# A change to a kernel

A Trainium2 kernel in raw Bass. Each change is traced through the code before it is run; then its result is given, and at the end why.

## The inputs

The reference program's inputs, by name, type and shape:

~~~text
x: float32 [8, 256, 128]
ctx_1024: float32 [8, 512, 128]
g_xattn: float32 [1]
g_ffn: float32 [1]
L0_xattn_ln_gamma: float32 [128]
L0_xattn_ln_beta: float32 [128]
L0_xattn_w_q: float32 [128, 1024]
L0_xattn_w_kv: float32 [128, 2048]
L0_xattn_w_out: float32 [1024, 128]
L0_xattn_b_out: float32 [128]
L0_xattn_gate: float32 [1]
L0_ffn_gate_w: float32 [128, 8]
L0_ffn_w1: float32 [8, 128, 512]
L0_ffn_w2: float32 [8, 512, 128]
~~~

## The kernel

This version passes the check below. Parts that the changes do not touch are left out, as marked.

~~~python
from contextlib import ExitStack
import concourse.bass as bass
from concourse import mybir
F32 = mybir.dt.float32
F32R = mybir.dt.float32r
F16 = mybir.dt.float16
BF16 = mybir.dt.bfloat16
U32 = mybir.dt.uint32
ALU = mybir.AluOpType
ACT = mybir.ActivationFunctionType
AX = mybir.AxisListType
P = 128
def gated_block(nc, x, ctx_1024, g_xattn, g_ffn, ln_gamma, ln_beta, w_q, w_kv, w_out, b_out, gate,
                gate_w, w1, w2, out):
    B, SQ, D = x.shape
    SK = ctx_1024.shape[1]
    INNER = w_q.shape[1]
    DH = 64
    H = INNER // DH
    PAIRS = H // 2
    QT = SQ // P
    KT = SK // P
    TT = B * QT
    E, _, F = w1.shape
    FT = F // P
    CAP = 160
    SLOTS = E * CAP
    ST_TILES = SLOTS // P
    SCALE = float(DH) ** -0.5
    EPS = 1e-5
    KQ = SK + SQ
    BQ, BK, AK, AQ = 0, SQ, KQ, KQ + SK
    STW = 2 * KQ
    H_QLO, H_KHI, H_QHI, H_KLO, H_QHI2 = 0, SQ, SQ + SK, 2 * SQ + SK, 2 * KQ
    HLW = 2 * KQ + SQ
    LIFT = 0.875
    BUFS = 4
    DROPPED = 4096.0
    xe_dram = nc.dram_tensor("expert_rows_in", (SLOTS, D), F32).ap()
    ye_dram = nc.dram_tensor("expert_rows_out", (SLOTS, D), F32).ap()
    with ExitStack() as ctx:
        def sb(name, shape, dt):
            return ctx.enter_context(nc.sbuf_tensor(name, shape, dt))
        def pb(name, shape, dt=F32):
            return ctx.enter_context(nc.psum_tensor(name, shape, dt))
        def sem(name):
            return ctx.enter_context(nc.semaphore(name))
# ... lines 48 to 54 left out
        w_lo = sb("w_lo", [P, 3 * INNER], F32R)
        wo = sb("wo", [P, PAIRS, D], F32)
        bo = sb("bo", [1, D], F32)
        ones1 = sb("ones1", [1, P], F32)
        X1 = sb("X1", [P, TT, D], F32)
        ctx_raw = sb("ctx_raw", [P, KT, D], F32)
        cT_hi = sb("cT_hi", [P, SK], F32R)
        cT_lo = sb("cT_lo", [P, SK], F32R)
        HL = sb("HL", [P, 2, HLW], F32R)
        ST = sb("ST", [P, BUFS, 2, STW], F32R)
        VH = sb("VH", [P, KT, H, DH + 2], F16)
        VL = sb("VL", [P, KT, H, DH], F16)
        P32 = sb("P32", [P, 2, KT * SQ], F32)
        PARTS = sb("PARTS", [P, 2, 2, 2, KT * SQ], F16)
        PHI, PLO = PARTS[:, 0], PARTS[:, 1]
        parts32 = PARTS[:].rearrange("p a b h n -> p (a b h n)").bitcast(F32)
        wraw = parts32[:, 0:3 * INNER]
        MX = sb("MX", [P, 2, 2, QT], F32)
        MROW = sb("MROW", [2, 2, 2, SQ], F32R)
        rden = sb("rden", [P, 2, 2 * QT], F32)
        O = sb("O", [P, QT, INNER], F32)
        OT = sb("OT", [P, QT * PAIRS, P], F32)
# ... lines 77 to 98 left out
        with ExitStack() as early:
            xT_hi = early.enter_context(nc.sbuf_tensor("xT_hi", [P, TT * P], F32R))
            xT_lo = early.enter_context(nc.sbuf_tensor("xT_lo", [P, TT * P], F32R))
# ... lines 102 to 159 left out
        v_hi_done = sem("v_hi_done")
        v_lo_done = sem("v_lo_done")
        pv_done = sem("pv_done")
        rden_done = sem("rden_done")
        norm_done = sem("norm_done")
        ot_psum = sem("ot_psum")
        ot_done = sem("ot_done")
        proj_psum = sem("proj_psum")
# ... lines 168 to 192 left out
        gathered = sem("gathered")
        final_done = sem("final_done")
        out_done = sem("out_done")
        x_t = x.rearrange("b (t p) d -> p (b t) d", p=P)
        out_t = out.rearrange("b (t p) d -> p (b t) d", p=P)
        ctx_t = ctx_1024.rearrange("b (t p) d -> b p t d", p=P)
        def slots(b):
            for hp in range(PAIRS):
                yield b * PAIRS + hp, hp
        def is_last(b):
            return isinstance(b, int) and b == B - 1
        def is_first(b):
            return isinstance(b, int) and b == 0
        def each_batch(eng, body):
            body(0)
            with eng.Fori(1, B - 1) as b:
                body(b)
            body(B - 1)
        def stack_value(b, hp):
            return b * (64 * PAIRS // BUFS) + 64 * (hp // BUFS + 1)
        def mrow_value(b, hp):
            return b * (32 * PAIRS // 2) + 32 * (hp // 2 + 1)
        def next_pair(b, hp, k):
            return (b, hp + k) if hp + k < PAIRS else (b + 1, hp + k - PAIRS)
        block = ctx.enter_context(nc.Block())
        @block.sync
        def _(sp):
            sp.dma_start(X1[:], x_t).then_inc(x_in, 16)
            sp.dma_start(ctx_raw[:], ctx_t[0]).then_inc(ctx_in, 16)
            sp.dma_start(wraw[:, 0:INNER], w_q).then_inc(w_in, 16)
            sp.dma_start(wraw[:, INNER:3 * INNER], w_kv).then_inc(w_in, 16)
            sp.dma_start(gamma[:], ln_gamma.rearrange("(p o) -> p o", o=1)).then_inc(small_in, 16)
# ... lines 225 to 227 left out
            sp.dma_start(bo[:], b_out.rearrange("(o n) -> o n", o=1)).then_inc(wo_in, 16)
            sp.dma_start(wo[:], w_out.rearrange("(c p) n -> p c n", p=P)).then_inc(wo_in, 16)
            sp.dma_start(gw[:], gate_w).then_inc(exp_w_in, 16)
            sp.dma_start(w1s[:], w1.rearrange("e d f -> d e f")).then_inc(exp_w_in, 16)
            sp.wait_ge(zeros_done, 1)
            sp.dma_start(xe_dram.rearrange("(p t) d -> p (t d)", p=P), zeros[:, 0:SLOTS]).then_inc(zeros_out, 16)
            def stacks(b, hp):
                j = b * PAIRS + hp
                buf, par = hp % BUFS, hp % 2
                sp.wait_ge(kq_lo_done, 2 * j + 2)
                sp.wait_ge(kq_hi_done, 2 * j + 2)
                if not (is_first(b) and hp < BUFS):
                    sp.wait_ge(score_psum, 4 * j - 4 * (BUFS - 1))
                for h in range(2):
                    parts = HL[64 * h:64 * h + 64, par, :].bitcast(F32)
                    both = bass.AP(parts.tensor, parts.offset, [parts.ap[0], [SQ, 2], [1, KQ]])
                    sp.dma_start(ST[0:64, buf, h, :].bitcast(F32).rearrange("p (g n) -> p g n", g=2), both)\
                      .then_inc(stack_in[buf], 16)
                    sp.dma_start(ST[64:128, buf, h, AK:STW].bitcast(F32), parts[:, H_KLO:H_KLO + KQ])\
                      .then_inc(stack_in[buf], 16)
            def max_rows(b, hp):
                j = b * PAIRS + hp
                buf, par = hp % BUFS, hp % 2
                sp.wait_ge(mrow_lo_done, j + 1)
                for r in range(2):
                    dst = ST[64 + r:65 + r, buf, :, BQ:BK]
                    sp.dma_start(dst.bitcast(F32), MROW[:, par, r, :].bitcast(F32)).then_inc(mrow_in[par], 16)
            sp.wait_ge(stack_consts, 4)
            stacks(0, 0)
            stacks(0, 1)
            max_rows(0, 0)
            def batch(b):
                for j, hp in slots(b):
                    if hp == 0 and not is_last(b):
                        sp.wait_ge(ctxt_psum, b + 1)
                        sp.dma_start(ctx_raw[:], ctx_t[b + 1]).then_inc(ctx_in, 16)
                    if not (is_last(b) and hp + 2 >= PAIRS):
                        stacks(*next_pair(b, hp, 2))
                    if not (is_last(b) and hp + 1 >= PAIRS):
                        max_rows(*next_pair(b, hp, 1))
            each_batch(sp, batch)
            sp.wait_ge(kq_psum, B * PAIRS)
            sp.dma_start(w2s[:], w2.rearrange("e (c p) d -> p e c d", p=P)).then_inc(w2_in, 16)
            sp.wait_ge(scattered, 16 * TT)
            sp.dma_start(xe, xe_dram.rearrange("(t p) d -> p t d", p=P)).then_inc(xe_in, 16)
            sp.wait_ge(yrow_done, 3)
            sp.dma_start(ye_dram.rearrange("(t p) d -> p t d", p=P), yrows).then_inc(ye_out, 16)
            sp.wait_ge(final_done, TT)
            sp.dma_start(out_t, X1[:]).then_inc(out_done, 16)
            sp.wait_ge(out_done, 16)
        @block.gpsimd
        def _(pool):
# ... lines 280 to 295 left out
            def batch(b):
                for j, hp in slots(b):
                    for h in range(2):
                        par = hp % 2
                        pool.wait_ge(exp_done, 4 * j + 2 * h + 2)
                        pool.wait_ge(phi0_done if h == 0 else phi1_done, j + 1)
                        if not (is_first(b) and hp < 2):
                            pool.wait_ge(pv_done, 2 * j - 4 + h + 1)
                        pool.tensor_tensor(PLO[:, par, h, :], P32[:, h, :], PHI[:, par, h, :],
                                           ALU.subtract).then_inc(plo_done, 1)
# ... lines 306 to 313 left out
            for t in range(TT):
                pool.indirect_dma_start(out=xe_dram, out_offset=bass.IndirectOffsetOnAxis(slot[:, t:t + 1], 0),
                                        in_=tok[:, t, :], in_offset=None, bounds_check=SLOTS - 1,
                                        oob_is_err=False).then_inc(scattered, 16)
            pool.wait_ge(ye_out, 16)
            pool.wait_ge(fetch_zero, 1)
            for t in range(TT):
                pool.indirect_dma_start(out=fetched[:, t, :], out_offset=None, in_=ye_dram,
                                        in_offset=bass.IndirectOffsetOnAxis(slot[:, t:t + 1], 0),
                                        bounds_check=SLOTS - 1, oob_is_err=False).then_inc(gathered, 16)
        @block.scalar
        def _(act):
# ... lines 326 to 340 left out
            def ctxt_hi(b):
                act.wait_ge(ctxt_psum, b + 1)
                act.activation(cT_hi[:], psX[:], ACT.Copy).then_inc(ctxt_hi_done, 1)
            def kq_hi(b, hp):
                j = b * PAIRS + hp
                act.wait_ge(kq_psum, j + 1)
                if not (is_first(b) and hp < 2):
                    pb_, php = (b, hp - 2) if hp >= 2 else (b - 1, hp - 2 + PAIRS)
                    act.wait_ge(stack_in[php % BUFS], stack_value(pb_, php))
                act.activation(HL[:, hp % 2, H_KHI:H_KHI + KQ], psKQ[:, 0:KQ], ACT.Copy).then_inc(kq_hi_done, 1)
                act.activation(HL[:, hp % 2, H_QHI2:H_QHI2 + SQ], psKQ[:, SK:KQ], ACT.Copy).then_inc(kq_hi_done, 1)
            def v_hi(b, half, kt):
                n = b * 2 * KT + half * KT + kt
                act.wait_ge(v_psum, n + 1)
                act.activation(VH[:, kt, 8 * half:8 * half + 8, 0:DH],
                               psX[:].rearrange("p (h d) -> p h d", d=DH), ACT.Copy).then_inc(v_hi_done, 1)
            def ot_copy(b, i):
                act.wait_ge(ot_psum, b * 4 + i + 1)
                if not (is_first(b)):
                    act.wait_ge(proj_psum, b)
                act.activation(OT[:, 4 * i:4 * i + 4, :], psX[:].rearrange("p (t c) -> p t c", c=P),
                               ACT.Copy).then_inc(ot_done, 1)
            def exps(j, c, first_pairs):
                h = c // 2
                act.wait_ge(score_psum, 4 * j + c + 1)
                if not (first_pairs):
                    act.wait_ge(plo_done, 2 * j - 2 + h + 1)
                act.activation(P32[:, h, 512 * (c % 2):512 * (c % 2) + 512], psS[c % 2][:], ACT.Exp,
                               scale=SCALE).then_inc(exp_done, 1)
            ctxt_hi(0)
            kq_hi(0, 0)
            kq_hi(0, 1)
            for kt in range(KT):
                v_hi(0, 0, kt)
            act.wait_ge(xt_lo_done, TT // 4)
            def batch(b):
                for j, hp in slots(b):
                    start = is_first(b) and hp == 0
                    exps(j, 0, start)
                    exps(j, 1, start)
                    exps(j, 2, start)
                    if not (is_last(b) and hp + 2 >= PAIRS):
                        kq_hi(*next_pair(b, hp, 2))
                    exps(j, 3, start)
                    act.wait_ge(exp_done, 4 * j + 4)
                    if not (is_first(b) and hp < 2):
                        act.wait_ge(pv_done, 2 * j - 2)
                    act.activation(PHI[:, hp % 2, 1, :], P32[:, 1, :], ACT.Copy).then_inc(phi1_done, 1)
                    if hp == 1 and not is_first(b):
                        for i in range(4):
                            ot_copy(b - 1, i)
                    if hp in (3, 4):
                        for kt in (2 * hp - 6, 2 * hp - 5):
                            v_hi(b, 1, kt)
                    if hp == 5 and not is_last(b):
                        ctxt_hi(b + 1)
                    if hp in (6, 7) and not is_last(b):
                        for kt in (2 * hp - 12, 2 * hp - 11):
                            v_hi(b + 1, 0, kt)
            each_batch(act, batch)
            for i in range(4):
                ot_copy(B - 1, i)
            for i in range(TT // 4):
                act.wait_ge(tokt_psum, i + 1)
                act.activation(tT[:, 512 * i:512 * i + 512], psS[i % 2][:], ACT.Copy).then_inc(tokt_done, 1)
            act.wait_ge(route, 2)
            act.activation(lexp[:], cand[:], ACT.Exp).then_inc(lexp_done, 1)
            for i in range(3):
# ... lines 409 to 419 left out
        def _(dve):
# ... lines 421 to 423 left out
            dve.memset(hot_padded[:, 0:TT, :], 0.0).then_inc(stack_consts, 1)
            def normalise(n, dst):
                for t in range(TT):
                    dve.bn_stats(stats[:, t, :], X1[:, t, :]).then_inc(stats_done, 1)
                for t in range(TT):
                    dve.wait_ge(stats_done, TT * n + t + 1)
                    dve.bn_aggr(mv[:, t, :], stats[:, t, :]).then_inc(mv_done, 1)
                dve.wait_ge(mv_done, TT * n + TT)
            dve.wait_ge(x_in, 16)
            normalise(0, None)
            dve.tensor_scalar(vv[:], mv[:, :, 1], 1.0 + EPS, EPS * EPS, ALU.mult, ALU.add).then_inc(vv_done, 1)
            dve.wait_ge(rstd_done, 1)
            for t in range(TT):
                dve.tensor_scalar(OT[:, t, :], X1[:, t, :], mv[:, t, 0:1], rstd[:, t:t + 1], ALU.subtract,
                                  ALU.mult).then_inc(xn_done, 1)
            for c in range(3):
# ... lines 440 to 449 left out
            def ctxt_lo(b):
                dve.wait_ge(ctxt_hi_done, b + 1)
                dve.tensor_tensor(cT_lo[:], psX[:], cT_hi[:].bitcast(F32), ALU.subtract).then_inc(ctxt_lo_done, 1)
            def kq_lo(b, hp):
                j = b * PAIRS + hp
                dve.wait_ge(kq_hi_done, 2 * j + 2)
                hl = HL[:, hp % 2, :]
                dve.tensor_tensor(hl[:, H_KLO:H_KLO + SK], psKQ[:, 0:SK],
                                  hl[:, H_KHI:H_KHI + SK].bitcast(F32), ALU.subtract).then_inc(kq_lo_done, 1)
                dve.tensor_tensor(hl[:, H_QLO:H_QLO + SQ], psKQ[:, SK:KQ],
                                  hl[:, H_QHI:H_QHI + SQ].bitcast(F32), ALU.subtract).then_inc(kq_lo_done, 1)
            def v_lo(b, half, kt):
                n = b * 2 * KT + half * KT + kt
                dve.wait_ge(v_hi_done, n + 1)
                dve.tensor_tensor(VL[:, kt, 8 * half:8 * half + 8, :], psX[:].rearrange("p (h d) -> p h d", d=DH),
                                  VH[:, kt, 8 * half:8 * half + 8, 0:DH], ALU.subtract).then_inc(v_lo_done, 1)
            def row_max(b, hp, h):
                j = b * PAIRS + hp
                dve.wait_ge(smax_psum, 2 * j + h + 1)
                if not (is_first(b) and hp < 2):
                    dve.wait_ge(mt_psum, j - 1)
                dve.tensor_reduce(MX[:, hp % 2, h, :], psM[:], AX.X, ALU.max).then_inc(max_done, 1)
            def max_row(b, hp):
                j = b * PAIRS + hp
                par = hp % 2
                dve.wait_ge(mt_psum, j + 1)
                if not (is_first(b) and hp < 2):
                    pb_, php = (b, hp - 2) if hp >= 2 else (b - 1, hp - 2 + PAIRS)
                    dve.wait_ge(mrow_in[par], mrow_value(pb_, php))
                dve.tensor_scalar(MROW[:, par, 0, :], psX[0:2, 0:SQ], -1.0, None, ALU.mult).then_inc(mrow_hi_done, 1)
                dve.wait_ge(mrow_hi_done, j + 1)
                dve.scalar_tensor_tensor(out=MROW[:, par, 1, :], in0=psX[0:2, 0:SQ], scalar=-1.0,
                                         in1=MROW[:, par, 0, :].bitcast(F32), op0=ALU.mult, op1=ALU.subtract)\
                   .then_inc(mrow_lo_done, 1)
            def normalise_heads(b, hp, start_of_all):
                j = b * PAIRS + hp
                sums = psO[:, 0:2 * QT * (DH + 1)].rearrange("p (g d) -> p g d", d=DH + 1)
                dve.wait_ge(pv_done, 2 * j + 2)
                dve.reciprocal(rden[:, hp % 2, :], sums[:, :, DH]).then_inc(rden_done, 1)
                dve.wait_ge(rden_done, j + 1)
                if hp == 0 and not start_of_all:
                    dve.wait_ge(ot_psum, b * 4)
                if start_of_all:
                    dve.wait_ge(zeros_out, 16)
                o = O[:, :, P * hp:P * hp + P].rearrange("p q (h d) -> p h q d", h=2)
                dve.tensor_tensor(o, sums[:, :, 0:DH].rearrange("p (h q) d -> p h q d", h=2),
                                  rden[:, hp % 2, :].rearrange("p (h q) -> p h q", h=2).unsqueeze(3)
                                  .to_broadcast([P, 2, QT, DH]), ALU.mult).then_inc(norm_done, 1)
            def add_attention(b):
                dve.wait_ge(proj_psum, b + 1)
                xs = X1[:, bass.ds(b * QT, QT), :]
                dve.scalar_tensor_tensor(out=xs, in0=psX[:, 0:QT * D].rearrange("p (q d) -> p q d", q=QT),
                                         scalar=gscale[:, 0:1], in1=xs, op0=ALU.mult, op1=ALU.add).then_inc(x1_done, 1)
            ctxt_lo(0)
            kq_lo(0, 0)
            kq_lo(0, 1)
            for kt in range(KT):
                v_lo(0, 0, kt)
            row_max(0, 0, 0)
            row_max(0, 0, 1)
            max_row(0, 0)
            dve.wait_ge(gscale_done, 1)
            def batch(b):
                for j, hp in slots(b):
                    more1 = not (is_last(b) and hp + 1 >= PAIRS)
                    if more1:
                        row_max(*next_pair(b, hp, 1), 0)
                        row_max(*next_pair(b, hp, 1), 1)
                    dve.wait_ge(exp_done, 4 * j + 2)
                    if not (is_first(b) and hp < 2):
                        dve.wait_ge(pv_done, 2 * j - 3)
                    dve.tensor_copy(PHI[:, hp % 2, 0, :], P32[:, 0, :]).then_inc(phi0_done, 1)
                    if not (is_last(b) and hp + 2 >= PAIRS):
                        kq_lo(*next_pair(b, hp, 2))
                    if more1:
                        max_row(*next_pair(b, hp, 1))
                    if not (is_first(b) and hp == 0):
                        pb_, php = (b, hp - 1) if hp >= 1 else (b - 1, PAIRS - 1)
                        normalise_heads(pb_, php, is_first(b) and hp == 1)
                    if hp == 2 and not is_first(b):
                        add_attention(b - 1)
                    if hp in (3, 4):
                        for kt in (2 * hp - 6, 2 * hp - 5):
                            v_lo(b, 1, kt)
                    if hp == 5 and not is_last(b):
                        ctxt_lo(b + 1)
                    if hp in (6, 7) and not is_last(b):
                        for kt in (2 * hp - 12, 2 * hp - 11):
                            v_lo(b + 1, 0, kt)
            each_batch(dve, batch)
            normalise_heads(B - 1, PAIRS - 1, False)
            add_attention(B - 1)
            dve.wait_ge(x1_done, B)
            normalise(1, None)
            dve.tensor_scalar(vv[:], mv[:, :, 1], EPS, None, ALU.add).then_inc(vv_done, 1)
            dve.wait_ge(rstd_done, 2)
            for t in range(TT):
                dve.tensor_scalar(tok[:, t, :], X1[:, t, :], mv[:, t, 0:1], rstd[:, t:t + 1], ALU.subtract,
                                  ALU.mult).then_inc(tok_done, 1)
            def wide(a):
                return a.unsqueeze(2).to_broadcast([P, TT, E])
            step = [0]
            def then(ins):
                step[0] += 1
                ins.then_inc(route, 1)
                dve.wait_ge(route, step[0])
# ... lines 556 to 566 left out
            then(dve.reciprocal(prob[:], lmax[:]))
            then(dve.tensor_scalar(prob[:], prob[:], tgates[:, 2:3], None, ALU.mult))
            dve.wait_ge(pos_psum, 1)
            then(dve.tensor_tensor(pose[:], psO[:, 0:TT * E].rearrange("p (t e) -> p t e", e=E), hot, ALU.mult))
# ... lines 571 to 588 left out
        def _(pe):
            def matmul3(dst, hi_l, lo_l, hi_r, lo_r):
                pe.matmul(dst, hi_l, hi_r, start=True, stop=False)
                pe.matmul(dst, hi_l, lo_r, start=False, stop=False)
                return pe.matmul(dst, lo_l, hi_r, start=False, stop=True)
            x_free = [None]
            def wait_x(free_when):
                if x_free[0]:
                    pe.wait_ge(*x_free[0])
                x_free[0] = free_when
            def ctx_transposes(b):
                pe.wait_ge(ctx_in, 16 * b + 16)
                wait_x((ctxt_lo_done, b + 1))
                for kt in range(KT):
                    last = pe.transpose(psX[:, P * kt:P * kt + P], ctx_raw[:, kt, :], ident[:])
                last.then_inc(ctxt_psum, 1)
            def kq_project(b, hp):
                j = b * PAIRS + hp
                if not (is_first(b) and hp == 0):
                    pe.wait_ge(kq_lo_done, 2 * j)
                if hp == 0:
                    pe.wait_ge(ctxt_lo_done, b + 1)
                k_cols = slice(INNER + P * hp, INNER + P * hp + P)
                q_cols = slice(P * hp, P * hp + P)
                xs = bass.ds(b * SQ, SQ)
                matmul3(psKQ[:, 0:SK], w_hi[:, k_cols], w_lo[:, k_cols], cT_hi[:], cT_lo[:])
                matmul3(psKQ[:, SK:KQ], w_hi[:, q_cols], w_lo[:, q_cols], xT_hi[:, xs], xT_lo[:, xs])\
                    .then_inc(kq_psum, 1)
            def v_project(b, half, kt):
                wait_x((v_lo_done, b * 2 * KT + half * KT + kt + 1))
                pe.wait_ge(ctxt_lo_done, b + 1)
                cs = slice(P * kt, P * kt + P)
                ws = slice(2 * INNER + 512 * half, 2 * INNER + 512 * half + 512)
                matmul3(psX[:], cT_hi[:, cs], cT_lo[:, cs], w_hi[:, ws], w_lo[:, ws]).then_inc(v_psum, 1)
            def max_scores(b, hp, h):
                j = b * PAIRS + hp
                buf = hp % BUFS
                if h == 0:
                    pe.wait_ge(stack_in[buf], stack_value(b, hp))
                if not (is_first(b) and hp == 0 and h == 0):
                    pe.wait_ge(max_done, 2 * j + h)
                for qt in range(QT):
                    last = pe.matmul(psM[:, qt, :], ST[:, buf, h, AQ + P * qt:AQ + P * qt + P],
                                     ST[:, buf, h, AK:AQ], start=True, stop=True)
                last.then_inc(smax_psum, 1)
            def max_transpose(b, hp):
                j = b * PAIRS + hp
                pe.wait_ge(max_done, 2 * j + 2)
                wait_x((mrow_lo_done, j + 1))
                for qt in range(QT):
                    last = pe.transpose(psX[0:2, P * qt:P * qt + P], MX[:, hp % 2, :, qt], ident[:])
                last.then_inc(mt_psum, 1)
            def scores(b, hp, c):
                j = b * PAIRS + hp
                buf, h = hp % BUFS, c // 2
                if c == 0:
                    pe.wait_ge(mrow_in[hp % 2], mrow_value(b, hp))
                if not (is_first(b) and hp == 0 and c < 2):
                    pe.wait_ge(exp_done, 4 * j + c - 1)
                for i in range(2):
                    kt = 2 * (c % 2) + i
                    dst = psS[c % 2][:, SQ * i:SQ * i + SQ]
                    pe.matmul(dst, ST[:, buf, h, AK + P * kt:AK + P * kt + P], ST[:, buf, h, AQ:STW], start=True, stop=False)
                    last = pe.matmul(dst, ST[:, buf, h, BK + P * kt:BK + P * kt + P], ST[:, buf, h, BQ:BK],
                                     start=False, stop=True)
                last.then_inc(score_psum, 1)
            def values(b, hp, h):
                j = b * PAIRS + hp
                par, head = hp % 2, 2 * hp + h
                pe.wait_ge(plo_done, 2 * j + h + 1)
                if h == 0:
                    if not (is_first(b) and hp == 0):
                        pe.wait_ge(norm_done, j)
                    if hp % 4 == 0:
                        pe.wait_ge(v_lo_done, b * 2 * KT + KT * (hp // 4 + 1))
                for qt in range(QT):
                    g = (h * QT + qt) * (DH + 1)
                    for kt in range(KT):
                        cs = slice(SQ * kt + P * qt, SQ * kt + P * qt + P)
                        phi, plo = PHI[:, par, h, cs], PLO[:, par, h, cs]
                        first_, last_ = kt == 0, kt == KT - 1
                        pe.matmul(psO[:, g:g + DH + 1], phi, VH[:, kt, head, 0:DH + 1], start=first_, stop=False)
                        pe.matmul(psO[:, g:g + DH], phi, VL[:, kt, head, :], start=False, stop=False)
                        last = pe.matmul(psO[:, g:g + DH + 1], plo, VH[:, kt, head, 0:DH + 1], start=False,
                                         stop=last_)
                last.then_inc(pv_done, 1)
            def o_transposes(b, i):
                wait_x((ot_done, b * 4 + i + 1))
                if i == 0:
                    pe.wait_ge(norm_done, b * PAIRS + PAIRS)
                for n in range(4):
                    qt, pair = divmod(4 * i + n, PAIRS)
                    last = pe.transpose(psX[:, P * n:P * n + P], O[:, qt, P * pair:P * pair + P], ident[:])
                last.then_inc(ot_psum, 1)
            def project(b):
                wait_x((x1_done, b + 1))
                pe.wait_ge(ot_done, b * 4 + 4)
                for qt in range(QT):
                    dst = psX[:, D * qt:D * qt + D]
                    pe.matmul(dst, ones1[:], bo[:], start=True, stop=False)
                    for pair in range(PAIRS):
                        last = pe.matmul(dst, OT[:, qt * PAIRS + pair, :], wo[:, pair, :], start=False,
                                         stop=(pair == PAIRS - 1))
                last.then_inc(proj_psum, 1)
            pe.wait_ge(ident_ready, 1)
            for i in range(TT // 4):
                wait_x((xt_f32, i + 1))
                for n in range(4):
                    pe.wait_ge(xn_done, 4 * i + n + 1)
                    last = pe.transpose(psX[:, P * n:P * n + P], OT[:, 4 * i + n, :], ident[:])
                last.then_inc(xt_psum, 1)
            ctx_transposes(0)
            pe.wait_ge(w_lo_done, 3)
            pe.wait_ge(xt_lo_done, TT // 4)
            kq_project(0, 0)
            kq_project(0, 1)
            pe.wait_ge(stack_consts, 4)
            for kt in range(KT):
                v_project(0, 0, kt)
            max_scores(0, 0, 0)
            max_scores(0, 0, 1)
            max_transpose(0, 0)
            pe.wait_ge(wo_in, 32)
            def batch(b):
                if not is_first(b):
                    x_free[0] = (v_lo_done, b * 2 * KT + KT)
                for j, hp in slots(b):
                    more1 = not (is_last(b) and hp + 1 >= PAIRS)
                    more2 = not (is_last(b) and hp + 2 >= PAIRS)
                    older = not (is_first(b) and hp == 0)
                    prev = (b, hp - 1) if hp >= 1 else (b - 1, PAIRS - 1)
                    if more1:
                        max_scores(*next_pair(b, hp, 1), 0)
                    scores(b, hp, 0)
                    scores(b, hp, 1)
                    if older:
                        values(*prev, 0)
                    if more1:
                        max_scores(*next_pair(b, hp, 1), 1)
                    scores(b, hp, 2)
                    if more2:
                        kq_project(*next_pair(b, hp, 2))
                    if more1:
                        max_transpose(*next_pair(b, hp, 1))
                    scores(b, hp, 3)
                    if older:
                        values(*prev, 1)
                    if hp == 1 and not is_first(b):
                        for i in range(4):
                            o_transposes(b - 1, i)
                    if hp == 2 and not is_first(b):
                        project(b - 1)
                    if hp in (3, 4):
                        for kt in (2 * hp - 6, 2 * hp - 5):
                            v_project(b, 1, kt)
                    if hp == 5 and not is_last(b):
                        ctx_transposes(b + 1)
                    if hp in (6, 7) and not is_last(b):
                        for kt in (2 * hp - 12, 2 * hp - 11):
                            v_project(b + 1, 0, kt)
                if is_last(b):
                    values(b, PAIRS - 1, 0)
                    values(b, PAIRS - 1, 1)
                    for i in range(4):
                        o_transposes(b, i)
                    project(b)
            each_batch(pe, batch)
            for i in range(TT // 4):
                if i >= 2:
                    pe.wait_ge(tokt_done, i - 1)
                for n in range(4):
                    pe.wait_ge(tok_done, 4 * i + n + 1)
                    last = pe.transpose(psS[i % 2][:, P * n:P * n + P], tok[:, 4 * i + n, :], ident[:])
                last.then_inc(tokt_psum, 1)
            pe.wait_ge(tokt_done, TT // 4)
            pe.wait_ge(exp_w_in, 32)
            for t in range(TT):
                last = pe.matmul(psX[:, E * t:E * t + E], tT[:, P * t:P * t + P], gw[:], start=True, stop=True)
            last.then_inc(logit_psum, 1)
            pe.wait_ge(route, 5)
            pe.wait_ge(pool_consts, 3)
            hots = hot_padded[:].rearrange("p t e -> p (t e)")
            pe.matmul(psO[:, 0:TT * E], tri[:], hots[:, TT * E:2 * TT * E], start=True, stop=False)
            for s in range(1, TT):
                last = pe.matmul(psO[:, 0:TT * E], ones_bf[:], hots[:, (TT - s) * E:(2 * TT - s) * E],
                                 start=False, stop=(s == TT - 1))
            last.then_inc(pos_psum, 1)
            pe.wait_ge(xe_in, 16)
            for i in range(3):
                if i == 2:
                    pe.wait_ge(xet_done, 1)
                for n in range(min(4, ST_TILES - 4 * i)):
                    last = pe.transpose(psS[i % 2][:, P * n:P * n + P], xe[:, 4 * i + n, :], ident[:])
                last.then_inc(xet_psum, 1)
            pe.wait_ge(xet_done, 3)
            pe.wait_ge(w2_in, 16)
            def up(e):
                for i in range(2):
                    if e:
                        pe.wait_ge(h_done, 2 * e - 1 + i)
                    for f in (2 * i, 2 * i + 1):
                        last = pe.matmul(psM[:, i, (f % 2) * CAP:(f % 2) * CAP + CAP], w1s[:, e, P * f:P * f + P],
                                         xeT[:, e * CAP:(e + 1) * CAP], start=True, stop=True)
                    last.then_inc(h_psum, 1)
            def down(e):
                pe.wait_ge(h_done, 2 * e + 2)
                if e >= 2:
                    pe.wait_ge(y_done, e - 1)
                for f in range(FT):
                    last = pe.matmul([psO, psX][e % 2][:, 0:CAP], w2s[:, e, f, :], hT[:, e % 2, f, :],
                                     start=(f == 0), stop=(f == FT - 1))
                last.then_inc(y_psum, 1)
            for e in range(E):
                up(e)
# ... lines 803 to 806 left out
            for i in range(3):
                if i == 2:
                    pe.wait_ge(yrow_done, 1)
                for n in range(min(4, ST_TILES - 4 * i)):
                    s = 4 * i + n
                    last = pe.transpose(psS[i % 2][:, P * n:P * n + P], yT[:, P * s:P * s + P], ident[:])
                last.then_inc(yrow_psum, 1)
_INS = ['x', 'ctx_1024', 'g_xattn', 'g_ffn', 'L0_xattn_ln_gamma', 'L0_xattn_ln_beta', 'L0_xattn_w_q',
        'L0_xattn_w_kv', 'L0_xattn_w_out', 'L0_xattn_b_out', 'L0_xattn_gate', 'L0_ffn_gate_w',
        'L0_ffn_w1', 'L0_ffn_w2']
_OUTS = [((8, 256, 128), 'float32')]
def kernel(**inputs):
# ... lines 819 to 824 left out
    for name in _INS:
        a = _np.ascontiguousarray(inputs[name])
        arrays[f"in_{name}_dram"] = a
        args[name] = nc.dram_tensor(f"in_{name}_dram", a.shape, _mybir.dt.from_np(a.dtype), kind="ExternalInput").ap()
    for i, (shape, dtype) in enumerate(_OUTS):
        dt = _mybir.dt.from_np(_np.dtype(dtype))
        out = nc.dram_tensor(f"out_{i}_dram", shape, dt, kind="ExternalOutput").ap()
# ... lines 832 to 838 left out
~~~

## The check

Each version is built for the chip and then run in the instruction-level simulator with its race detector on. The run must end, and the outputs must be finite and agree with the reference within bounds. A version can fail by a data race, a semaphore race, a deadlock, NaN or inf, wrong values, a read of memory that it has not written, or a refusal by the build. The simulator fills memory that was never written with NaN and refuses most reads of bytes that still belong to an earlier tile. The race detector takes semaphore waits and drains, with what follows from them, as order. Queue order serves between TensorE's matmuls and transposes, except in the row-tile case below; on another engine it does not order a compute instruction's write after an earlier compute instruction's read, whatever the distance. It also counts as data races, when nothing orders them, two engines on one PSUM bank and 32-partition quadrant, reads included; two matmuls from different row tiles of one tiling mode into one bank and quadrant; and two Pool instructions in which different Q7 cores both read or both write the same 16 partitions, the cores being counted from each operand's start partition. A wait on an engine's compute instruction covers its earlier compute instructions. Most reads of SBUF or PSUM bytes last written under another tensor's name are refused, padding included.

## Change 1, to the kernel above

~~~diff
--- before.py
+++ after.py
@@ -34,7 +34,8 @@
     H_QLO, H_KHI, H_QHI, H_KLO, H_QHI2 = 0, SQ, SQ + SK, 2 * SQ + SK, 2 * KQ
     HLW = 2 * KQ + SQ
     LIFT = 0.875
-    BUFS = 4
+    AHEAD = 3
+    BUFS = AHEAD + 1
     DROPPED = 4096.0
     xe_dram = nc.dram_tensor("expert_rows_in", (SLOTS, D), F32).ap()
     ye_dram = nc.dram_tensor("expert_rows_out", (SLOTS, D), F32).ap()
@@ -199,6 +200,8 @@
         def slots(b):
             for hp in range(PAIRS):
                 yield b * PAIRS + hp, hp
+        def back(b, hp, k):
+            return (b, hp - k) if hp >= k else (b - 1, hp - k + PAIRS)
         def is_last(b):
             return isinstance(b, int) and b == B - 1
         def is_first(b):
@@ -212,6 +215,15 @@
             return b * (64 * PAIRS // BUFS) + 64 * (hp // BUFS + 1)
         def mrow_value(b, hp):
             return b * (32 * PAIRS // 2) + 32 * (hp // 2 + 1)
+        V_PRE = [(0, kt) for kt in range(KT - 1)]
+        V_GROUPS = {0: (0, 0, KT - 1), 5: (1, 0, 0), 6: (1, 0, 1), 7: (1, 0, 2)}
+        V_GROUPS.update({1 + kt: (0, 1, kt) for kt in range(KT)})
+        OT_STEPS = {1: (0, 1), 2: (2, 3)}
+        PROJECT_STEP = 3
+        CTX_STEP = 4
+        def v_group(b, hp):
+            later, half, kt = V_GROUPS[hp]
+            return None if later and is_last(b) else (b + later, half, kt)
         def next_pair(b, hp, k):
             return (b, hp + k) if hp + k < PAIRS else (b + 1, hp + k - PAIRS)
         block = ctx.enter_context(nc.Block())
@@ -253,18 +265,18 @@
                     dst = ST[64 + r:65 + r, buf, :, BQ:BK]
                     sp.dma_start(dst.bitcast(F32), MROW[:, par, r, :].bitcast(F32)).then_inc(mrow_in[par], 16)
             sp.wait_ge(stack_consts, 4)
-            stacks(0, 0)
-            stacks(0, 1)
+            for hp in range(AHEAD):
+                stacks(0, hp)
             max_rows(0, 0)
             def batch(b):
                 for j, hp in slots(b):
                     if hp == 0 and not is_last(b):
                         sp.wait_ge(ctxt_psum, b + 1)
                         sp.dma_start(ctx_raw[:], ctx_t[b + 1]).then_inc(ctx_in, 16)
-                    if not (is_last(b) and hp + 2 >= PAIRS):
-                        stacks(*next_pair(b, hp, 2))
                     if not (is_last(b) and hp + 1 >= PAIRS):
                         max_rows(*next_pair(b, hp, 1))
+                    if not (is_last(b) and hp + AHEAD >= PAIRS):
+                        stacks(*next_pair(b, hp, AHEAD))
             each_batch(sp, batch)
             sp.wait_ge(kq_psum, B * PAIRS)
             sp.dma_start(w2s[:], w2.rearrange("e (c p) d -> p e c d", p=P)).then_inc(w2_in, 16)
@@ -368,35 +380,31 @@
                 act.activation(P32[:, h, 512 * (c % 2):512 * (c % 2) + 512], psS[c % 2][:], ACT.Exp,
                                scale=SCALE).then_inc(exp_done, 1)
             ctxt_hi(0)
-            kq_hi(0, 0)
-            kq_hi(0, 1)
-            for kt in range(KT):
-                v_hi(0, 0, kt)
+            for hp in range(AHEAD):
+                kq_hi(0, hp)
+            for half, kt in V_PRE:
+                v_hi(0, half, kt)
             act.wait_ge(xt_lo_done, TT // 4)
             def batch(b):
                 for j, hp in slots(b):
                     start = is_first(b) and hp == 0
                     exps(j, 0, start)
                     exps(j, 1, start)
+                    if v_group(b, hp):
+                        v_hi(*v_group(b, hp))
                     exps(j, 2, start)
-                    if not (is_last(b) and hp + 2 >= PAIRS):
-                        kq_hi(*next_pair(b, hp, 2))
+                    if not (is_last(b) and hp + AHEAD >= PAIRS):
+                        kq_hi(*next_pair(b, hp, AHEAD))
                     exps(j, 3, start)
                     act.wait_ge(exp_done, 4 * j + 4)
                     if not (is_first(b) and hp < 2):
                         act.wait_ge(pv_done, 2 * j - 2)
                     act.activation(PHI[:, hp % 2, 1, :], P32[:, 1, :], ACT.Copy).then_inc(phi1_done, 1)
-                    if hp == 1 and not is_first(b):
-                        for i in range(4):
+                    if hp in OT_STEPS and not is_first(b):
+                        for i in OT_STEPS[hp]:
                             ot_copy(b - 1, i)
-                    if hp in (3, 4):
-                        for kt in (2 * hp - 6, 2 * hp - 5):
-                            v_hi(b, 1, kt)
-                    if hp == 5 and not is_last(b):
+                    if hp == CTX_STEP and not is_last(b):
                         ctxt_hi(b + 1)
-                    if hp in (6, 7) and not is_last(b):
-                        for kt in (2 * hp - 12, 2 * hp - 11):
-                            v_hi(b + 1, 0, kt)
             each_batch(act, batch)
             for i in range(4):
                 ot_copy(B - 1, i)
@@ -501,10 +509,10 @@
                 dve.scalar_tensor_tensor(out=xs, in0=psX[:, 0:QT * D].rearrange("p (q d) -> p q d", q=QT),
                                          scalar=gscale[:, 0:1], in1=xs, op0=ALU.mult, op1=ALU.add).then_inc(x1_done, 1)
             ctxt_lo(0)
-            kq_lo(0, 0)
-            kq_lo(0, 1)
-            for kt in range(KT):
-                v_lo(0, 0, kt)
+            for hp in range(AHEAD):
+                kq_lo(0, hp)
+            for half, kt in V_PRE:
+                v_lo(0, half, kt)
             row_max(0, 0, 0)
             row_max(0, 0, 1)
             max_row(0, 0)
@@ -512,31 +520,28 @@
             def batch(b):
                 for j, hp in slots(b):
                     more1 = not (is_last(b) and hp + 1 >= PAIRS)
+                    if not (is_first(b) and hp < 2):
+                        normalise_heads(*back(b, hp, 2), is_first(b) and hp == 2)
                     if more1:
                         row_max(*next_pair(b, hp, 1), 0)
-                        row_max(*next_pair(b, hp, 1), 1)
                     dve.wait_ge(exp_done, 4 * j + 2)
                     if not (is_first(b) and hp < 2):
                         dve.wait_ge(pv_done, 2 * j - 3)
                     dve.tensor_copy(PHI[:, hp % 2, 0, :], P32[:, 0, :]).then_inc(phi0_done, 1)
-                    if not (is_last(b) and hp + 2 >= PAIRS):
-                        kq_lo(*next_pair(b, hp, 2))
+                    if more1:
+                        row_max(*next_pair(b, hp, 1), 1)
+                    if v_group(b, hp):
+                        v_lo(*v_group(b, hp))
                     if more1:
                         max_row(*next_pair(b, hp, 1))
-                    if not (is_first(b) and hp == 0):
-                        pb_, php = (b, hp - 1) if hp >= 1 else (b - 1, PAIRS - 1)
-                        normalise_heads(pb_, php, is_first(b) and hp == 1)
-                    if hp == 2 and not is_first(b):
+                    if not (is_last(b) and hp + AHEAD >= PAIRS):
+                        kq_lo(*next_pair(b, hp, AHEAD))
+                    if hp == PROJECT_STEP and not is_first(b):
                         add_attention(b - 1)
-                    if hp in (3, 4):
-                        for kt in (2 * hp - 6, 2 * hp - 5):
-                            v_lo(b, 1, kt)
-                    if hp == 5 and not is_last(b):
+                    if hp == CTX_STEP and not is_last(b):
                         ctxt_lo(b + 1)
-                    if hp in (6, 7) and not is_last(b):
-                        for kt in (2 * hp - 12, 2 * hp - 11):
-                            v_lo(b + 1, 0, kt)
             each_batch(dve, batch)
+            normalise_heads(B - 1, PAIRS - 2, False)
             normalise_heads(B - 1, PAIRS - 1, False)
             add_attention(B - 1)
             dve.wait_ge(x1_done, B)
@@ -700,52 +705,47 @@
             ctx_transposes(0)
             pe.wait_ge(w_lo_done, 3)
             pe.wait_ge(xt_lo_done, TT // 4)
-            kq_project(0, 0)
-            kq_project(0, 1)
+            for hp in range(AHEAD):
+                kq_project(0, hp)
             pe.wait_ge(stack_consts, 4)
-            for kt in range(KT):
-                v_project(0, 0, kt)
+            for half, kt in V_PRE:
+                v_project(0, half, kt)
             max_scores(0, 0, 0)
             max_scores(0, 0, 1)
             max_transpose(0, 0)
             pe.wait_ge(wo_in, 32)
             def batch(b):
                 if not is_first(b):
-                    x_free[0] = (v_lo_done, b * 2 * KT + KT)
+                    x_free[0] = (v_lo_done, b * 2 * KT + KT - 1)
                 for j, hp in slots(b):
                     more1 = not (is_last(b) and hp + 1 >= PAIRS)
-                    more2 = not (is_last(b) and hp + 2 >= PAIRS)
+                    ahead = not (is_last(b) and hp + AHEAD >= PAIRS)
                     older = not (is_first(b) and hp == 0)
-                    prev = (b, hp - 1) if hp >= 1 else (b - 1, PAIRS - 1)
                     if more1:
                         max_scores(*next_pair(b, hp, 1), 0)
                     scores(b, hp, 0)
                     scores(b, hp, 1)
                     if older:
-                        values(*prev, 0)
+                        values(*back(b, hp, 1), 0)
                     if more1:
                         max_scores(*next_pair(b, hp, 1), 1)
+                    if v_group(b, hp):
+                        v_project(*v_group(b, hp))
                     scores(b, hp, 2)
-                    if more2:
-                        kq_project(*next_pair(b, hp, 2))
+                    if ahead:
+                        kq_project(*next_pair(b, hp, AHEAD))
                     if more1:
                         max_transpose(*next_pair(b, hp, 1))
                     scores(b, hp, 3)
                     if older:
-                        values(*prev, 1)
-                    if hp == 1 and not is_first(b):
-                        for i in range(4):
+                        values(*back(b, hp, 1), 1)
+                    if hp in OT_STEPS and not is_first(b):
+                        for i in OT_STEPS[hp]:
                             o_transposes(b - 1, i)
-                    if hp == 2 and not is_first(b):
+                    if hp == PROJECT_STEP and not is_first(b):
                         project(b - 1)
-                    if hp in (3, 4):
-                        for kt in (2 * hp - 6, 2 * hp - 5):
-                            v_project(b, 1, kt)
-                    if hp == 5 and not is_last(b):
+                    if hp == CTX_STEP and not is_last(b):
                         ctx_transposes(b + 1)
-                    if hp in (6, 7) and not is_last(b):
-                        for kt in (2 * hp - 12, 2 * hp - 11):
-                            v_project(b + 1, 0, kt)
                 if is_last(b):
                     values(b, PAIRS - 1, 0)
                     values(b, PAIRS - 1, 1)
~~~

### Trace

1. The hunks in order.
 - Constants: `AHEAD = 3`, `BUFS = AHEAD + 1`, still 4, so `ST` and `stack_in` keep their sizes.
 - Helpers: `back` is added.
 - Tables: `V_PRE`, `V_GROUPS`, `OT_STEPS`, `PROJECT_STEP`, `CTX_STEP` and `v_group` are added; they place the users of `psX`, `VH`, `VL`, `OT`, `cT_*`.
 - Sync: three stacks are issued up front; in the loop `max_rows` of pair j+1 precedes `stacks` of pair j+3 (`ST`, `HL`, `MROW`, `stack_in`, `mrow_in`).
 - Scalar: three `kq_hi` up front; one `v_hi` per step after `exps(j, 1)`; `kq_hi` of j+3; `ot_copy` split over steps 1 and 2; `ctxt_hi` at step 4.
 - Vector: `normalise_heads` moves to the step's start and handles pair j-2; the second `row_max` moves after the PHI copy; `v_lo`, `max_row`, `kq_lo` are reordered; `add_attention` at step 3; one extra `normalise_heads` at the tail.
 - Tensor: three `kq_project` up front; one `v_project` per step; `o_transposes` over steps 1 and 2; `project` at step 3; `ctx_transposes` at step 4; the batch-start `x_free` value becomes `b * 2 * KT + KT - 1`.

2. Sizes. The output is 8 x 256 x 128, so B=8, SQ=256, QT=2. Four `ot_copy` of four tiles cover `QT * PAIRS`=16, so PAIRS=8. The four 128-column context transposes and the V tables fit KT=4. `V_GROUPS` then has keys 0 to 7, so `V_GROUPS[hp]` never misses.

3. Does a stack three pairs ahead overwrite a live `ST` buffer? Pair J=j+3 uses buffer J%4, last held by pair j-1. The wait is `score_psum >= 4*J - 12` = 4j, which is met when pair j-1's fourth chunk is done. For J=4 the value is 4, pair 0 complete. `max_rows` of that pair comes later on the same sync queue, behind that wait. Closed.

4. Does `HL`, with only two parities, survive the longer lead? `kq_hi(0, 2)` writes parity 0 and waits `stack_in[0] >= stack_value(0, 0)` = 64. Sync issues stack 0 after `stack_consts` 4 and `kq_lo_done` 2, both available without pair 2. In the loop pair j+3 waits on the stack of j+1, issued at step j-2. `kq_lo` waits `kq_hi_done`, so its writes follow the same DMA. `stack_in[0]` next rises for pair 4, which needs pair 4's `kq_hi`, later on ACT, so that wait has one set of increments. Closed.

5. V numbering. `V_PRE` gives n=0,1,2; step 0 gives n=3; steps 1 to 4 give n=4 to 7; steps 5 to 7 give the next batch's 0 to 2. Counts rise in order on PE, ACT and DVE. `values(b, 0, 0)` runs at step 1 and needs `v_lo_done` 8b+4, produced at step 0. `values(b, 4, 0)` runs at step 5 and needs 8b+8, produced at step 4. The overwrite of heads 0 to 7 starts at step 5, after pair 3's values at step 4 on PE, with `v_hi` waiting on `v_psum`. This part is sound.

6. The `x_free` reset. At step 7 `v_project(b+1, 0, 2)` is now followed by `max_transpose`, so the last `psX` reader before batch b+1 is `max_row`, while `x_free` names only `v_lo_done`. Can step 0's `v_project` overwrite `psX` under that read? Before it PE runs `scores(b, 0, 0)`, which waits `mrow_in[0] >= mrow_value(b, 0)`. The DMA behind that count is issued after `mrow_lo_done`, incremented by the last read in `max_row`. The order holds through sync, so there is no race here.

7. The context at step 4. `kq_project(b, 7)` and `v_project(b, 1, 3)` precede `ctx_transposes(b+1)` on PE, and `ctxt_hi` waits on `ctxt_psum`, so the old `cT_hi` and `cT_lo` are finished with. `kq_project(b+1, 0)` at step 5 waits `ctxt_lo_done` b+2, given by DVE at step 4. Closed.

8. `normalise_heads` in batch 0. At step 2 DVE handles pair 0 with `start_of_all` true, waiting `pv_done` 2 and `zeros_out`. PE reached `values(0, 0, 1)` at the end of step 1. At step 2 `values(0, 1, 0)` waits `norm_done >= 1`, which that call supplies. No `ot_psum` wait is involved because the flag is true. Batch 0 goes through.

9. Batch 1, steps 0 and 1. DVE normalises pairs 6 and 7 of batch 0, bringing `norm_done` to 8. PE at step 1 runs `values(1, 0, 0)` with `norm_done >= 8`, met. At the end of step 1 `for i in OT_STEPS[hp]` runs `o_transposes(0, 0)` and `o_transposes(0, 1)`, the first needing `norm_done` 8, met. `ot_psum` becomes 2. The other two transposes belong to the end of step 2.

10. Batch 1, step 2. Can DVE normalise pair (1, 0) before those two transposes? DVE begins with `normalise_heads(*back(b, hp, 2), is_first(b) and hp == 2)`, that is (1, 0), flag false. `pv_done` 18 is met by `values(1, 0, 1)` at PE step 1. Then `if hp == 0 and not start_of_all: dve.wait_ge(ot_psum, b * 4)` asks for `ot_psum >= 4`. The value is 2. DVE stops until PE issues `o_transposes(0, 2)` and `o_transposes(0, 3)`.

11. PE in the same step. `max_scores(1, 3, 0)` waits `max_done` 22, supplied by `row_max` of pair (1, 2) at DVE step 1. `scores(1, 2, 0)` and `scores(1, 2, 1)` can run. Next comes `values(*back(b, hp, 1), 0)` = pair (1, 1), j=9, with `pe.wait_ge(norm_done, j)` = 9. Eight normalisations are complete; the ninth is pair (1, 0), the one DVE holds behind `ot_psum`. The `o_transposes` loop stands after this call in PE's program, so PE cannot reach it.

12. Could another increment release either wait? `ot_psum` is raised in the printed code only by `o_transposes`; the early x transposes raise `xt_psum`. `norm_done` is raised only by `normalise_heads`. The left-out PE lines stand in the expert section after the loop, so they cannot run first. In the earlier version pair (1, 0) was normalised during step 1, with all four transposes at PE's step 1 end and pair (1, 1)'s values only at step 2, so no such cycle existed. Each engine's wait blocks its own stream, so reordering by timing cannot help.

13. Remaining places. `project` at step 3 and `add_attention` after `kq_lo` form no cycle by themselves, since PE's step 3 needs only DVE work ahead of `add_attention`. The tail's two `normalise_heads` cover pairs 62 and 63, each after its `pv_done`.

14. Weighing. The cycle of steps 10 and 11, DVE on `ot_psum >= 4` and PE on `norm_done >= 9`, is met at b=1, hp=2 on every schedule. No race or refusal was found ahead of it. The forecast is a run that stops with PE and DVE waiting on each other.

Verdict before the run: it deadlocks (chance of passing: 2 in 100).

### Result

The version deadlocked.

~~~text
DeadlockException: Deadlock detected!
simulate(): machine quiescent with 42 timeline(s) still parked — deadlock:
  core 0 I-1191: parked on SemWait { wait: SyncWait { sync_type: semaphore, id: 144, ant_name: Some("v_psum"), wait_mode: sem_ge_reg, wait_value: None, wait_reg: Some("Activation_tmp_1188") }, receive_overhead_ns: 8 }
  core 0 I-2111: parked on SemWait { wait: SyncWait { sync_type: semaphore, id: 150, ant_name: Some("ot_psum"), wait_mode: sem_ge_reg, wait_value: None, wait_reg: Some("DVE_tmp_2108") }, receive_overhead_ns: 7 }
  core 0 I-228: parked on SemWait { wait: SyncWait { sync_type: semaphore, id: 136, ant_name: Some("mrow_lo_done"), wait_mode: sem_ge_reg, wait_value: None, wait_reg: Some("SP_tmp_210") }, receive_overhead_ns: 0 }
  core 0 I-3812: parked on SemWait { wait: SyncWait { sync_type: semaphore, id: 149, ant_name: Some("norm_done"), wait_mode: sem_ge_reg, wait_value: None, wait_reg: Some("PE_tmp_3504") }, receive_overhead_ns: 29 }
[cut]
~~~

## Trying a fix

Steps 10 and 11 found this: DVE's parked `ot_psum` wait (I-2111) wants 4 where step 1 yields 2, while PE's parked `norm_done` wait (I-3812) wants 9. ACT's `v_psum` and SP's `mrow_lo_done` waits follow. The fault is `OT_STEPS`, which leaves transposes 2 and 3 behind `values(1, 1, 0)`.

~~~diff
--- before.py
+++ after.py
@@ -219,5 +219,5 @@
         V_GROUPS = {0: (0, 0, KT - 1), 5: (1, 0, 0), 6: (1, 0, 1), 7: (1, 0, 2)}
         V_GROUPS.update({1 + kt: (0, 1, kt) for kt in range(KT)})
-        OT_STEPS = {1: (0, 1), 2: (2, 3)}
+        OT_STEPS = {1: (0, 1, 2, 3)}
         PROJECT_STEP = 3
         CTX_STEP = 4
~~~

All four transposes now end PE's step 1, so `ot_psum` reaches 4b before DVE normalises pair (b, 0) at step 2. They need `norm_done` 8b, met at DVE step 1, and `ot_done` from ACT's matching copies, which wait on nothing later. `project` at step 3 still finds `ot_done` 4b. The lead of three pairs, the V schedule and the later normalisation stay. The remaining risk is a fault in later batches or left-out lines that the stop hid. Chance of passing: 88 in 100.

The patched version passed the check.

The pass confirms that four transposes at step 1 break the cycle and that no later batch hid a second fault; the patched version was not run on a chip. The patch cures the fault. It gives up the spread of `o_transposes` and `ot_copy` over two steps. Moving only PE's last two ahead of `values` would not do: transpose 3 needs `ot_done` from a copy that ACT runs after `exps(j, 3)`, hence after `scores(b, hp, 3)`.

## Why change 1 failed

The wait in `normalise_heads`, `dve.wait_ge(ot_psum, b * 4)`, guards `O` against overwriting before the previous batch's transposes have read it. The rule: no wait may need an increment that stands behind a wait which itself needs, directly or through other engines, an increment that comes after the first wait in its own engine's program. Before the change all four transposes ended PE step 1, ahead of pair (1, 1)'s values in step 2. The Trainium skill's page on debugging hangs lists unsatisfiable semaphore waits as a cause, so a chip would hang too (not run).

The trace in hindsight. Steps 10 and 11 decided it and hold. The recount agrees: pair (1, 0) has j=8, so its `pv_done` need is 18, and `max_done` 22 comes from DVE step 1. The message names registers, not values, so the batch and step rest on the arithmetic. Step 12's remark on left-out PE lines is sound, since they stand after the batch loop. The closures of steps 3 to 7 on `ST`, `HL`, V and `psX` agree with the code, and the patched version keeps those lines and passes.

To carry over. When a producer's work is split over later steps and a consumer's is delayed, take each wait for the full count and check, trip by trip, that nothing ahead of the producer's last part waits, directly or through another engine, for work that the consumer issues behind that wait. Waiting for the consumer's earlier work is safe in this respect.
